# A change to a kernel

A Trainium2 kernel in raw Bass. Each change is traced through the code before it is run; then its result is given, and at the end why.

## The inputs

From the reference program:

~~~python
kernel_name = 'mk_adj_ffn_d1_adj_r2_f91e2a'
~~~

The reference program's inputs, by name, type and shape:

~~~text
x: float32 [64, 128, 384]
adj: float32 [64, 128, 128]
L0_gnn_Wq: float32 [384, 384]
L0_gnn_Wk: float32 [384, 384]
L0_gnn_Wv: float32 [384, 384]
L0_gnn_bv: float32 [384]
L0_gnn_Wo: float32 [384, 384]
L0_gnn_bo: float32 [384]
L0_ffn_router_w: float32 [4, 384]
L0_ffn_router_b: float32 [4]
L0_ffn_w1: float32 [4, 384, 768]
L0_ffn_b1: float32 [4, 768]
L0_ffn_w2: float32 [4, 768, 384]
L0_ffn_b2: float32 [4, 384]
L0_ffn_ln_g: float32 [384]
L0_ffn_ln_b: float32 [384]
~~~

## The kernel

This version passes the check below. Parts that the changes do not touch are left out, as marked.

~~~python
from contextlib import ExitStack
import concourse.bass as bass
from concourse import mybir
F32 = mybir.dt.float32
F32R = mybir.dt.float32r
I32 = mybir.dt.int32
ALU = mybir.AluOpType
ACT = mybir.ActivationFunctionType
AX = mybir.AxisListType
P = 128
BANK = 512
EPS = 1e-5
LOWEST = -3.4028234e38
# ... lines 14 to 17 left out
def reached(engine, semaphore, count):
    if not isinstance(count, int) or count > 0:
        engine.wait_ge(semaphore, count)
def gnn_moe_kernel(nc, x, adj, Wq, Wk, Wv, bv, Wo, bo, router_w, router_b, w1, b1, w2, b2, ln_g, ln_b, out):
    B, N, D = x.shape
    E, _, F = w1.shape
    HEAD = 32
    HEADS = D // HEAD
    DC = D // P
    FC = F // P
    QUAD = P // HEAD
    PAIRS = B // 2
    K = 2
    SCALE = float(D) ** -0.5
    PTC = HEADS * N // BANK
    HPB = BANK // N
    HALF = F // 2
# ... lines 35 to 41 stand in the diff
    w1h_dram = nc.dram_tensor("w1h_scratch", (E, P, DC, F), F32, kind="Internal").ap()
    w2_dram = nc.dram_tensor("w2_scratch", (2, E, P, FC, D), F32, kind="Internal").ap()
    ut_dram = nc.dram_tensor("ut_scratch", (B, P, 2, DC, N), F32, kind="Internal").ap()
    with ExitStack() as ctx:
# ... lines 46 to 49 left out
        def sem(name):
            return ctx.enter_context(nc.semaphore(name))
# ... lines 52 to 64 left out
        w1_lo = sb("w1_lo", [P, E, DC, F], F32R)
# ... lines 66 to 83 left out
        att = [sb(f"att{g}", [P, HEADS, N], F32, s1) for g in range(2)]
        fold = sb("fold", [P, HEADS, N // 2], F32, s1)
        prob = [sb(f"prob{g}", [P, HEADS, N], F32, s1) for g in range(2)]
        v_sb = [[sb(f"v_sb{p}{g}", [P, D], F32, s1) for g in range(2)] for p in range(2)]
        pt = [sb(f"pt{c}", [P, BANK], F32, s1) for c in range(PTC)]
        inv_t = sb("inv_t", [P, DC, N], F32, s1)
        inv_sum = [sb("inv_sum0", [P, HEADS, HEAD], F32, s1)]
# ... lines 91 to 97 left out
        inv_sum.append(sb("inv_sum1", [P, HEADS, HEAD], F32, s1))
        part = sb("part", [P, HEADS, FOLDED + 1], F32, s1)
        neg_max = [sb(f"neg_max{g}", [P, HEADS], F32, s1) for g in range(2)]
        row_sum = [sb(f"row_sum{g}", [P, HEADS], F32, s1) for g in range(2)]
        folded = sb("folded", [P, HEADS], F32, s1)
        pad = sb("pad", [P, HEADS], F32, s1)
        guarded = sb("guarded", [P, HEADS], F32, s1)
        inverse_sum = sb("inverse_sum", [P, HEADS], F32, s1)
# ... lines 106 to 115 left out
        rw_t = sb("rw_t", [P, DC, E], F32, s1)
        rw_wide = sb("rw_wide", [P, DC, E, P], F32, s1)
        rb_wide = sb("rb_wide", [P, E], F32, s1)
        e_wide = sb("e_wide", [P, E], F32, s1)
        e_less = sb("e_less", [P, E], F32, s1)
        logit = sb("logit", [P, ROUTED, E], F32, s1)
        hit = sb("hit", [P, ROUTED, E], F32, s1)
        top = sb("top", [P, K, ROUTED], F32, s1)
        top_e = sb("top_e", [P, K, ROUTED], F32, s1)
        g_tmp = sb("g_tmp", [P, 2, ROUTED], F32, s1)
        factor = sb("factor", [P, 2, K, ROUTED], F32, s1)
        s1.close()
        w1_hi = sb("w1_hi", [P, E, DC, F], F32R)
        b1_wide = sb("b1_wide", [P, E, 2, HALF])
        b2_wide = sb("b2_wide", [P, E, D])
        ut_in = [sb(f"ut_in{m}", [P, 2, DC, N], F32R) for m in range(2)]
        w2_lo = sb("w2_lo", [P, E, FC, D], F32R)
        w2_hi = sb("w2_hi", [P, E, FC, D], F32R)
# ... lines 134 to 136 left out
        at_hi = sb("at_hi", [P, FC, N], F32R)
        at_lo = sb("at_lo", [P, FC, N], F32R)
# ... lines 139 to 142 left out
        bank = [ps(f"bank{i}", [P, BANK]) for i in range(8)]
# ... lines 144 to 150 left out
        xu_stored = [[sem(f"xu_stored{p}{g}") for g in range(2)] for p in range(2)]
        ut_stored = [sem(f"ut_stored{g}") for g in range(2)]
        st1_done, mv1_ready = sem("st1_done"), sem("mv1_ready")
        rs1_eps, rs1_root, rs1_ready, xn_done = sem("rs1_eps"), sem("rs1_root"), sem("rs1_ready"), sem("xn_done")
        xt_mm, xt_hi_done, xt_lo_done = sem("xt_mm"), sem("xt_hi_done"), sem("xt_lo_done")
        qk_mm, qk_done = sem("qk_mm"), sem("qk_done")
        v_mm, v_done = sem("v_mm"), sem("v_done")
        s_mm, max_done, exp_done = sem("s_mm"), sem("max_done"), sem("exp_done")
        fold_done, extreme_done, folded_done = sem("fold_done"), sem("extreme_done"), sem("folded_done")
        pad_done, guard_done, inv12_done, inv_done = sem("pad_done"), sem("guard_done"), sem("inv12_done"), sem("inv_done")
        pt_mm, pt_act, pt_vec = sem("pt_mm"), sem("pt_act"), sem("pt_vec")
        in_mm, inv_taken = sem("in_mm"), sem("inv_taken")
        o_mm, ot_done, ot_hi_done, ot_lo_done = sem("o_mm"), sem("ot_done"), sem("ot_hi_done"), sem("ot_lo_done")
        wo_mm, xbo_done, x1_done = sem("wo_mm"), sem("xbo_done"), sem("x1_done")
        st2_done, mv2_ready = sem("st2_done"), sem("mv2_ready")
# ... lines 166 to 172 stand in the diff
        lo_stored = [sem(f"lo_stored{p}") for p in range(3)]
        wide_loaded, ln_loaded = sem("wide_loaded"), sem("ln_loaded")
        xz_loaded = [sem(f"xz_loaded{m}") for m in range(4)]
        ut_loaded = [sem(f"ut_loaded{m}") for m in range(2)]
# ... lines 177 to 199 left out
        def expert_steps(engine, step):
            for b in range(4):
                step(b, b % 4, b // 4)
            engine.wait_ge(routed, 2)
            with engine.Fori(1, B // 4 - 1) as i:
                for m in range(4):
                    step(i * 4 + m, m, i)
            for b in range(B - 4, B + 2):
                step(b, b % 4, b // 4)
        def reached_before(engine, semaphore, count):
            reached(engine, semaphore, count)
            if not isinstance(count, int):
                engine.sem_inc(passed, 1)
        def piece(h):
            return h - FIRST if 0 <= h - FIRST < 2 * PIECES else None
        def piece_tiles(j):
            if j < PIECES:
                e, c, s = j // FC, j % FC // 2, j % 2
                return w1_lo[:, e, c, s * HALF:(s + 1) * HALF], stage_hi[j % 3][:]
            return stage_lo[j % 3][:], stage_hi[j % 3][:]
        def graph(b, ahead):
            return not isinstance(b, int) or 0 <= b + ahead < B
        def flat(v):
            return v.rearrange("p c n -> p (c n)")
        hid_ps, at_ps, y_ps = bank[0:2], bank[2:4], bank[4:6]
        @block.sync
        def _(sp):
# ... lines 227 to 240 left out
            sp.dma_start(bv_wide[:], bv.rearrange("(o d) -> o d", o=1).partition_broadcast(P)).then_inc(bv_loaded, 16)
            load_projection(3)
            for t in range(2):
                load_adj(t)
                load_residual(t)
            sp.dma_start(bo_wide[:], bo.rearrange("(o d) -> o d", o=1).partition_broadcast(P)).then_inc(small_loaded, 16)
# ... lines 247 to 254 stand in the diff
                sp.dma_start(stage_lo[j % 3][:].bitcast(F32), w2[e, c * P:(c + 1) * P, :]).then_inc(piece_loaded[j % 3], 16)
            def store_piece(j):
                sp.wait_ge(piece_lo, j + 1)
                if j < PIECES:
                    e, c, s = j // FC, j % FC // 2, j % 2
                    sp.dma_start(w1h_dram[e, :, c, s * HALF:(s + 1) * HALF], stage_hi[j % 3][:].bitcast(F32)).then_inc(hi_stored[j % 3], 16)
                else:
# ... lines 262 to 317 stand in the diff
                    reached(sp, xn_done, 2 * (t + 2) + 2)
                    load_x(t + 4)
                if piece(h - 1) is not None:
# ... lines 321 to 327 stand in the diff
                    sp.dma_start(xu_dram[n], xu[slot(n)][:, n % 2]).then_inc(xu_stored[slot(n)][n % 2], 16)
                    reached(sp, ut_lo_done, n + 1)
                    sp.dma_start(ut_dram[n], ut_out[n % 2][:].bitcast(F32)).then_inc(ut_stored[n % 2], 16)
                if h % 2 == 0 and 2 <= t < PAIRS:
                    for g in range(2):
                        sp.wait_ge(xu_stored[t % 2][g], 16 * (t // 2))
# ... lines 334 to 337 left out
            for g in range(2):
                for p in range(2):
                    sp.wait_ge(xu_stored[p][g], 16 * (B // 4))
                sp.wait_ge(ut_stored[g], 16 * (B // 2))
            def one(tensor, b):
                return tensor[b] if isinstance(b, int) else tensor[bass.ds(b, 1)].rearrange("o n d -> (o n) d")
            def load_xz(b, m):
                source = xu_dram[b] if isinstance(b, int) else xu_dram[bass.ds(b, 1)].rearrange("o n s d -> (o n) s d")
# ... lines 346 to 351 stand in the diff
                    load_ut(b + 2, m)
            def send(b, m):
                reached(sp, out_ready, b + 1)
# ... lines 355 to 358 left out
            def load_rest():
                sp.wait_ge(routed, 2)
                load_xz(2, 2)
                load_xz(3, 3)
                sp.dma_start(lng_wide[:], ln_g.rearrange("(o d) -> o d", o=1).partition_broadcast(P)).then_inc(ln_loaded, 16)
                sp.dma_start(lnb_wide[:], ln_b.rearrange("(o d) -> o d", o=1).partition_broadcast(P)).then_inc(ln_loaded, 16)
            def expert_step(b, m, lap):
                finish(b, m)
                if isinstance(b, int) and b == 0:
# ... lines 368 to 376 left out
        def _(pe):
# ... lines 378 to 383 left out
            def transpose_weights(m):
                pe.wait_ge(w_loaded[m], 16)
                for dc in range(DC):
# ... lines 387 to 389 left out
                    for oc in range(DC):
                        last = nc.tensor.transpose(bank[n % 4][:, oc * P:(oc + 1) * P],
                                                   w_raw[m][:, oc, dc * P:(dc + 1) * P], ident[:])
                    last.then_inc(wt_mm, 1)
            def scores(n):
                p, cols = slot(n), slice((n % 2) * N, (n % 2 + 1) * N)
# ... lines 396 to 399 left out
                reached(pe, pooled_done, n - 3)
                for c in range(DC):
                    for r in range(QUAD):
                        rows = slice(HEAD * r, HEAD * (r + 1))
                        last = nc.tensor.matmul(bank[r][:, c * N:(c + 1) * N], q_t[p][rows, c, cols], k_t[p][rows, c, cols],
                                                start=True, stop=True)
                last.then_inc(s_mm, 1)
            def project_qk(h):
# ... lines 408 to 412 left out
                reached(pe, ot_done, h - 1)
                reached(pe, inv_taken, h - 1)
                for oc in range(DC):
                    acc = bank[4 + oc // 2][:, (oc % 2) * 2 * N:(oc % 2 + 1) * 2 * N]
                    last = split_product(acc, [(wt_hi[m][:, c, oc * P:(oc + 1) * P], wt_lo[m][:, c, oc * P:(oc + 1) * P]) for c in range(DC)],
                                         [(xt_hi[t % 2][:, c, :], xt_lo[t % 2][:, c, :]) for c in range(DC)])
                    if oc > 0:
                        last.then_inc(qk_mm, 1)
            def project_v(n):
                p, cols = slot(n), slice((n % 2) * N, (n % 2 + 1) * N)
                if n == 0:
                    pe.wait_ge(wt_lo_done, 3 * DC)
                reached(pe, xt_lo_done, n + 1)
                reached(pe, v_done, n)
                split_product(bank[7][:, 0:D], [(xt_hi[p][:, c, cols], xt_lo[p][:, c, cols]) for c in range(DC)],
                              [(wt_hi[2][:, c, :], wt_lo[2][:, c, :]) for c in range(DC)]).then_inc(v_mm, 1)
            def project_o(n):
                reached(pe, ot_lo_done, n + 1)
                reached(pe, xt_lo_done, min(n + 7, B))
                g = n % 2
                split_product(bank[6][:, 0:D], [(ot_hi[g][:, c, :], ot_lo[g][:, c, :]) for c in range(DC)],
                              [(wt_hi[3][:, c, :], wt_lo[3][:, c, :]) for c in range(DC)]).then_inc(wo_mm, 1)
            def transpose_probs(n, c):
                reached(pe, exp_done, HEADS * n + HPB * (c + 1))
# ... lines 437 to 441 left out
                for i in range(HPB):
                    last = nc.tensor.transpose(bank[c][:, i * N:(i + 1) * N], prob[n % 2][:, c * HPB + i, :], ident[:])
                last.then_inc(pt_mm, 1)
            def spread_inverse(n):
# ... lines 446 to 448 left out
                for c in range(DC):
                    last = nc.tensor.transpose(bank[5][:, c * N:(c + 1) * N], inv_sum[n % 2][:, QUAD * c:QUAD * (c + 1)].rearrange("p h d -> p (h d)"), ident[:])
                last.then_inc(in_mm, 1)
            def attend(n):
# ... lines 453 to 455 left out
                reached(pe, v_done, n + 1)
                reached(pe, qk_done, qk_count(n + 1))
                reached(pe, ot_done, n)
                for c in range(DC):
                    for r in range(QUAD):
                        hh, head = r * DC + c, QUAD * c + r
                        last = nc.tensor.matmul(bank[4][HEAD * r:HEAD * (r + 1), c * N:(c + 1) * N], v_sb[p][g][:, head * HEAD:(head + 1) * HEAD],
                                                pt[hh // HPB][:, (hh % HPB) * N:(hh % HPB + 1) * N], start=True, stop=True)
                last.then_inc(o_mm, 1)
            def transpose_u(n):
                reached(pe, u_done, n + 1)
                reached(pe, max_done, QUAD * min(n + 4, B))
                reached(pe, pooled_done, n)
                for c in range(DC):
                    last = nc.tensor.transpose(bank[3][:, c * N:(c + 1) * N], xu[slot(n)][:, n % 2, 1, c * P:(c + 1) * P], ident[:])
                last.then_inc(ut_mm, 1)
            def transpose_x(n):
                reached(pe, xn_done, n + 1)
                reached(pe, xt_lo_done, n)
                reached(pe, x1_done, n - 6)
                for c in range(DC):
                    last = nc.tensor.transpose(bank[6][:, c * N:(c + 1) * N], xn[n % 2][:, c * P:(c + 1) * P], ident[:])
                last.then_inc(xt_mm, 1)
            def logits(half):
                graphs = slice(half * ROUTED, (half + 1) * ROUTED)
                pe.wait_ge(pooled_done, (half + 1) * ROUTED)
                pe.wait_ge(const_ready, 2)
                reached(pe, routed, half)
                for e in range(E):
                    for c in range(DC):
                        last = nc.tensor.matmul(bank[7][:, D + e * ROUTED:D + (e + 1) * ROUTED], rw_wide[:, c, e, :], pooled[:, graphs, c],
                                                start=c == 0, stop=c == DC - 1)
                last.then_inc(logit_mm, 1)
            pe.wait_ge(ident_ready, 2)
            transpose_weights(0)
            for h in STEPS:
# ... lines 492 to 504 left out
                if has(h - 1):
                    transpose_probs(h - 1, 2)
                if has(h - 1):
# ... lines 508 to 514 stand in the diff
                if has(h + 5):
                    transpose_x(h + 5)
                if h == -4:
                    transpose_weights(1)
# ... lines 519 to 525 stand in the diff
            pe.wait_ge(pt_act, 2 * B)
            pe.wait_ge(pt_vec, B)
            pe.wait_ge(ot_done, B)
            pe.wait_ge(inv_taken, B)
            def choice(b, k):
                i = b * K + k
                cell = expert[0:1].rearrange("p b k -> p (b k)")
                cell = cell[:, i:i + 1] if isinstance(i, int) else cell[:, bass.ds(i, 1)]
                return pe.value_load(cell, min_val=0, max_val=E - 1)
            def transpose_act(b, k):
                i = b * K + k
                reached(pe, at_lo_done, 2 * i)
                for c in range(FC):
# ... lines 539 to 543 left out
            def first_layer(b, k, m, lap, e):
                i = b * K + k
                reached(pe, ut_loaded[m % 2], 16 * (2 * lap + m // 2 + 1))
                for s in range(2):
                    reached(pe, hid_done, 2 * i + s - 1)
                    last = split_product(hid_ps[s][:, 0:HALF], [(ut_in[m % 2][:, 0, c, :], ut_in[m % 2][:, 1, c, :]) for c in range(DC)],
                                         [tuple(w[:].rearrange("p e c f -> p (e c f)")[:, bass.ds(e * (DC * F) + (c * F + s * HALF), HALF)]
                                                for w in (w1_hi, w1_lo)) for c in range(DC)])
                last.then_inc(h_mm, 1)
            def second_layer(b, k, m, e):
# ... lines 554 to 556 left out
                for s in range(2):
                    reached(pe, at_lo_done, 2 * i + s + 1)
                    chunks = range(s * DC, (s + 1) * DC)
                    last = split_product(y_ps[m % 2][:, 0:D], [(at_hi[:, c, :], at_lo[:, c, :]) for c in chunks],
                                         [tuple(w[:].rearrange("p e c d -> p (e c d)")[:, bass.ds(e * (FC * D) + c * D, D)]
                                                for w in (w2_hi, w2_lo)) for c in chunks],
                                         start=k == 0 and s == 0, stop=k == K - 1 and s == 1)
                last.then_inc(y_mm, 1)
            def expert_step(b, m, lap):
                for k in range(K):
                    first_e = choice(b, k) if graph(b, 0) else None
                    if graph(b, -1):
                        second_e = choice(b - 1, k)
# ... lines 570 to 575 stand in the diff
                        second_layer(b - 1, k, m - 1, second_e)
            expert_steps(pe, expert_step)
        @block.scalar
        def _(act):
            def round_weights(m):
                for n in range(m * DC, (m + 1) * DC):
                    act.wait_ge(wt_mm, n + 1)
                    nc.scalar.activation(wt_hi[m][:, n % DC, :], bank[n % 4][:, 0:D], ACT.Copy).then_inc(wt_hi_done, 1)
            def round_o(n):
                g = n % 2
                reached(act, ot_done, n + 1)
                reached(act, wo_mm, n - 1)
                reached(act, ot_lo_done, n - 1)
                nc.scalar.activation(flat(ot_hi[g][:]), flat(ot[g][:]), ACT.Copy).then_inc(ot_hi_done, 1)
            def round_x(n):
                p, cols = slot(n), slice((n % 2) * N, (n % 2 + 1) * N)
                reached(act, xt_mm, n + 1)
                nc.scalar.activation(xt_hi[p][:, :, cols], bank[6][:, 0:D].rearrange("p (c n) -> p c n", c=DC), ACT.Copy).then_inc(xt_hi_done, 1)
            def exps(n, quadrants):
                g = n % 2
                for r in quadrants:
                    reached(act, max_done, QUAD * n + r + 1)
                    if r == 0:
                        reached(act, pt_mm, PTC * (n - 1))
                        reached(act, guard_done, n - 1)
                    for c in range(DC):
                        hh, head = r * DC + c, QUAD * c + r
                        nc.scalar.activation(prob[g][:, hh, :], att[g][:, head, :], ACT.Exp, bias=neg_max[g][:, head:head + 1], scale=-1.0,
                                             accum_out=row_sum[g][:, head:head + 1]).then_inc(exp_done, 1)
# ... lines 605 to 609 left out
            def take_qk(h):
                m, p = h % 2, slot(h + 2)
                to, scale = (q_t[p], SCALE) if m == 0 else (k_t[p], 1.0)
                reached(act, qk_mm, 2 * (h + 2) + 1)
                nc.scalar.activation(to[:, 0:2, :], bank[4][:].rearrange("p (c n) -> p c n", c=2), ACT.Copy, scale=scale).then_inc(qk_done, 1)
                reached(act, qk_mm, 2 * (h + 2) + 2)
                nc.scalar.activation(to[:, 2, :], bank[5][:, 0:2 * N], ACT.Copy, scale=scale).then_inc(qk_done, 1)
            def take_probs(n, c):
                reached(act, pt_mm, PTC * n + c + 1)
                nc.scalar.activation(pt[c][:], bank[c][:], ACT.Copy).then_inc(pt_act, 1)
            def round_u(n):
                g = n % 2
                reached(act, ut_mm, n + 1)
                reached(act, ut_stored[g], 16 * (n // 2))
                nc.scalar.activation(flat(ut_out[g][:, 0]), bank[3][:, 0:D], ACT.Copy).then_inc(ut_hi_done, 1)
            def take_inverse(n):
                reached(act, in_mm, n + 1)
                reached(act, ot_done, n)
                nc.scalar.activation(flat(inv_t[:]), bank[5][:, 0:D], ACT.Copy).then_inc(inv_taken, 1)
            def normalise_x(n):
                g = n % 2
                reached(act, rs1_ready, n + 1)
                reached(act, xt_mm, n - 1)
                nc.scalar.activation(xn[g][:], x_in[slot(n)][:, g, :], ACT.Identity, bias=shift1[g][:], scale=rs1[g][:]).then_inc(xn_done, 1)
# ... lines 634 to 648 stand in the diff
                    nc.scalar.preload_act_table(ACT.Gelu)
                if has(h + 4):
                    round_x(h + 4)
                if h == -3:
# ... lines 653 to 669 stand in the diff
                    take_inverse(h - 1)
                if has(h + 5):
                    normalise_x(h + 5)
                if h == -5:
                    round_weights(0)
                if h == -3:
                    round_weights(2)
                if h == -2:
# ... lines 678 to 683 stand in the diff
                    act.wait_ge(xu_stored[p][g], 16 * (B // 4))
                act.wait_ge(ut_stored[g], 16 * (B // 2))
            def choice(b, k):
                i = b * K + k
                cell = expert[0:1].rearrange("p b k -> p (b k)")
                cell = cell[:, i:i + 1] if isinstance(i, int) else cell[:, bass.ds(i, 1)]
                return act.value_load(cell, min_val=0, max_val=E - 1)
# ... lines 691 to 721 left out
            def invert(b, k, e):
# ... lines 723 to 726 left out
                    act.wait_ge(miss_done, i + 1)
                    nc.scalar.activation(miss2[:], half_t[:], ACT.Square, scale=-1.0, bias=one_col[:]).then_inc(miss2_done, 1)
                with act.Else():
# ... lines 730 to 738 stand in the diff
                    if k == 0 and graph(b, -1):
                        split_act_hi(b - 1, 1, m - 1)
                    if k == 1 and graph(b, 0):
# ... lines 742 to 746 left out
        def _(pool):
# ... lines 748 to 753 left out
            for e in range(E):
                nc.gpsimd.memset(e_wide[:, e:e + 1], float(e))
                last = nc.gpsimd.memset(e_less[:, e:e + 1], float(e - E))
# ... lines 757 to 761 left out
            def rest_of_o(n):
                g = n % 2
                reached(pool, ot_hi_done, n + 1)
                reached(pool, wo_mm, n - 1)
                nc.gpsimd.tensor_tensor(flat(ot_lo[g][:]), flat(ot[g][:]), flat(ot_hi[g][:]).bitcast(F32), ALU.subtract).then_inc(ot_lo_done, 1)
            def root1(n):
                g = n % 2
                reached(pool, mv1_ready, n + 1)
                reached(pool, xn_done, n - 1)
                nc.gpsimd.tensor_scalar(rs1[g][:], mv1[g][:, 1:2], EPS, None, ALU.add).then_inc(rs1_eps, 1)
# ... lines 772 to 774 left out
                nc.gpsimd.tensor_scalar(shift1[g][:], mv1[g][:, 0:1], rs1[g][:], -1.0, ALU.mult, ALU.mult).then_inc(rs1_ready, 1)
            def root2(n):
# ... lines 777 to 779 left out
                nc.gpsimd.tensor_scalar(rs2[g][:], mv2[g][:, 1:2], EPS, None, ALU.add).then_inc(rs2_eps, 1)
# ... lines 781 to 783 left out
                nc.gpsimd.tensor_scalar(shift2[g][:], mv2[g][:, 0:1], rs2[g][:], -1.0, ALU.mult, ALU.mult).then_inc(rs2_ready, 1)
            def fold_scores(n):
# ... lines 786 to 788 left out
                nc.gpsimd.tensor_scalar(part[:, :, FOLDED], neg_max[g][:], -1.0, None, ALU.mult).then_inc(extreme_done, 1)
                width = N // 2
                nc.gpsimd.tensor_tensor(fold[:], att[g][:, :, 0:width], att[g][:, :, width:N], ALU.add).then_inc(fold_done, 1)
                for level in range(1, FOLDS):
                    pool.wait_ge(fold_done, FOLDS * n + level)
                    width //= 2
                    to = part if level == FOLDS - 1 else fold
                    nc.gpsimd.tensor_tensor(to[:, :, 0:width], fold[:, :, 0:width], fold[:, :, width:2 * width], ALU.add).then_inc(fold_done, 1)
            def guard_sums(n):
                reached(pool, folded_done, n + 1)
                nc.gpsimd.tensor_scalar(pad[:], folded[:], 0.0, HUGE, ALU.is_equal, ALU.mult).then_inc(pad_done, 1)
# ... lines 800 to 802 left out
                nc.gpsimd.tensor_tensor(guarded[:], pad[:], row_sum[n % 2][:], ALU.add).then_inc(guard_done, 1)
            def add_output_bias(n):
                p, g = slot(n), n % 2
                reached(pool, xu_loaded[p], 16 * (pair(n) // 2 + 1))
                nc.gpsimd.tensor_tensor(xu[p][:, g, 0, :], xu[p][:, g, 0, :], bo_wide[:], ALU.add).then_inc(xbo_done, 1)
# ... lines 808 to 822 left out
            pool.wait_ge(routed, 1)
            def expert_step(b, m, lap):
                if graph(b, -2):
# ... lines 826 to 830 left out
                    nc.gpsimd.tensor_scalar(rs_z[:], mv_z[:, 1:2], EPS, None, ALU.add).then_inc(rs_z_eps, 1)
# ... lines 832 to 834 left out
                    nc.gpsimd.tensor_tensor(z, z, lng_wide[:], ALU.mult).then_inc(zg_done, 1)
                    reached(pool, zg_done, b - 1)
                    nc.gpsimd.tensor_tensor(z, z, x1, ALU.add).then_inc(zx_done, 1)
                    reached(pool, zx_done, b - 1)
                    nc.gpsimd.tensor_tensor(z, z, lnb_wide[:], ALU.add).then_inc(out_ready, 1)
            expert_steps(pool, expert_step)
        @block.vector
        def _(dve):
# ... lines 843 to 867 left out
            def greatest_part(n):
                reached(dve, fold_done, FOLDS * (n + 1))
# ... lines 870 to 872 left out
            def invert_sums(n):
# ... lines 874 to 877 left out
                nc.vector.tensor_reduce(inv_sum[g][:], inverse_sum[:].rearrange("p (h o i) -> p h o i", o=1, i=1).to_broadcast([P, HEADS, HEAD, 1]),
                                        AX.X, ALU.max).then_inc(inv_done, 1)
            def residual(n):
                p, g = slot(n), n % 2
                reached(dve, wo_mm, n + 1)
                reached(dve, xbo_done, n + 1)
                nc.vector.tensor_tensor(xu[p][:, g, 0, :], bank[6][:, 0:D], xu[p][:, g, 0, :], ALU.add).then_inc(x1_done, 1)
# ... lines 885 to 889 left out
            def take_probs(n):
                c = PTC - 1
                reached(dve, pt_mm, PTC * n + c + 1)
                nc.vector.tensor_copy(pt[c][:], bank[c][:]).then_inc(pt_vec, 1)
            def rest_of_u(n):
                g = n % 2
                reached(dve, ut_hi_done, n + 1)
                nc.vector.tensor_tensor(flat(ut_out[g][:, 1]), bank[3][:, 0:D], flat(ut_out[g][:, 0]).bitcast(F32), ALU.subtract).then_inc(ut_lo_done, 1)
# ... lines 898 to 904 left out
            def sum_nodes(n):
                nc.vector.tensor_reduce(pooled[:, n, :], bank[3][:, 0:D].rearrange("p (c n) -> p c n", c=DC), AX.X, ALU.add).then_inc(pooled_done, 1)
            def divide(n):
                g = n % 2
                reached(dve, o_mm, n + 1)
                reached(dve, inv_taken, n + 1)
                reached(dve, ot_lo_done, n - 1)
                nc.vector.tensor_tensor(flat(ot[g][:]), bank[4][:, 0:D], flat(inv_t[:]), ALU.mult).then_inc(ot_done, 1)
            def take_v(n):
                if n == 0:
                    dve.wait_ge(bv_loaded, 16)
                reached(dve, v_mm, n + 1)
                nc.vector.tensor_tensor(v_sb[slot(n)][n % 2][:], bank[7][:, 0:D], bv_wide[:], ALU.add).then_inc(v_done, 1)
# ... lines 918 to 922 left out
            def chained(instruction):
                steps[0] += 1
                instruction.then_inc(route_step, 1)
                dve.wait_ge(route_step, steps[0])
            def over_experts(v):
# ... lines 928 to 958 stand in the diff
                if h == 2:
                    dve.wait_ge(small_loaded, 16 * (2 + DC))
                    nc.vector.tensor_scalar(rw_wide[:].rearrange("p c e n -> p (c e) n"),
                                            rw_t[:].rearrange("p c (e o) -> p (c e) o", o=1).to_broadcast([P, DC * E, P]),
                                            1.0 / N, None, ALU.mult).then_inc(const_ready, 1)
# ... lines 964 to 982 left out
                if h == -2:
                    rest_of_weights(3)
                if has(h - 3):
# ... lines 986 to 1007 stand in the diff
                cell = cell[:, i:i + 1] if isinstance(i, int) else cell[:, bass.ds(i, 1)]
                return dve.value_load(cell, min_val=0, max_val=E - 1)
            def split_act_lo(b, k, m):
                i = b * K + k
                col = (m * K + k) % 4
                for s in range(2):
                    reached(dve, at_hi_done, 2 * i + s + 1)
                    nc.vector.scalar_tensor_tensor(out=flat(at_lo[:, s * DC:(s + 1) * DC, :]), in0=at_ps[s][:, 0:HALF],
                                                   scalar=gate_col[:, col, 1:2], in1=flat(at_hi[:, s * DC:(s + 1) * DC, :]).bitcast(F32),
                                                   op0=ALU.mult, op1=ALU.subtract).then_inc(at_lo_done, 1)
            def take_hidden(b, k, m, lap, e):
# ... lines 1019 to 1021 left out
                g = g[:, 2 * i:2 * i + 2] if isinstance(i, int) else g[:, bass.ds(i * 2, 2)]
                nc.vector.tensor_copy(gate_col[:, col, :], g).then_inc(gate_copied, 1)
                reached(dve, h_mm, i + 1)
                for s in range(2):
                    nc.vector.tensor_tensor(hid[k][:, s], hid_ps[s][:, 0:HALF],
                                            b1_wide[:].rearrange("p e s f -> p (e s f)")[:, bass.ds(e * F + s * HALF, HALF)],
                                            ALU.add).then_inc(hid_done, 1)
            def add_output_bias(b, k, m, lap, e):
# ... lines 1030 to 1035 left out
                nc.vector.scalar_tensor_tensor(out=z, in0=b2_wide[:].rearrange("p e d -> p (e d)")[:, bass.ds(e * D, D)],
                                               scalar=gate_col[:, col, 0:1], in1=z, op0=ALU.mult, op1=ALU.add).then_inc(bias_done, 1)
            def activate_first(b, k, e):
                i = b * K + k
                with dve.If(e == SILU):
                    for s in range(2):
                        dve.wait_ge(tanh_done, 2 * i + s + 1)
                        nc.vector.scalar_tensor_tensor(out=hid[k][:, s], in0=half_t[:, s], scalar=1.0, in1=hid[k][:, s],
                                                       op0=ALU.add, op1=ALU.mult).then_inc(a_ready[k], 1)
                with dve.Else():
                    dve.nop()
            def activate_second(b, k, e):
                i = b * K + k
                with dve.If(e == MISH):
                    dve.wait_ge(seed_done, i + 1)
                    nc.vector.scalar_tensor_tensor(out=half_t[:], in0=half_t[:], scalar=1.0, in1=inverse[:],
                                                   op0=ALU.add, op1=ALU.mult).then_inc(miss_done, 1)
                    dve.wait_ge(miss_done, i + 1)
                    nc.vector.scalar_tensor_tensor(out=inverse[:], in0=half_t[:], scalar=2.0, in1=inverse[:],
                                                   op0=ALU.subtract, op1=ALU.mult).then_inc(newton_done, 1)
                    dve.wait_ge(newton_done, i + 1)
                    dve.wait_ge(miss2_done, i + 1)
                    nc.vector.scalar_tensor_tensor(out=inverse[:], in0=miss2[:], scalar=1.0, in1=inverse[:],
                                                   op0=ALU.add, op1=ALU.mult).then_inc(inverse_done, 1)
                    dve.wait_ge(inverse_done, i + 1)
                    for s in range(2):
                        nc.vector.scalar_tensor_tensor(out=hid[k][:, s], in0=inverse[:, s], scalar=0.5, in1=hid[k][:, s],
                                                       op0=ALU.add, op1=ALU.mult).then_inc(a_ready[k], 1)
# ... lines 1064 to 1067 left out
            def add_experts(b, m):
# ... lines 1069 to 1071 left out
                nc.vector.tensor_tensor(z, y_ps[m % 2][:, 0:D], z, ALU.add).then_inc(z_added, 1)
# ... lines 1073 to 1076 left out
            def normalise_z(b, m):
                z = xz[m][:, 1, :]
                reached(dve, rs_z_ready, b + 1)
                nc.vector.tensor_scalar(z, z, mv_z[:, 0:1], rs_z[:], ALU.subtract, ALU.mult).then_inc(zn_done, 1)
            def expert_step(b, m, lap):
                for k in range(K):
                    if graph(b, 0):
                        if isinstance(b, int) and b == 0 and k == 0:
                            dve.wait_ge(wide_loaded, 32)
# ... lines 1086 to 1091 left out
                        add_output_bias(b, k, m, lap, e)
                    if k == 0 and graph(b, -1):
                        split_act_lo(b - 1, 1, m - 1)
                    if k == 1 and graph(b, 0):
# ... lines 1096 to 1104 stand in the diff
            expert_steps(dve, expert_step)
_INS = ["x", "adj", "L0_gnn_Wq", "L0_gnn_Wk", "L0_gnn_Wv", "L0_gnn_bv", "L0_gnn_Wo", "L0_gnn_bo", "L0_ffn_router_w",
        "L0_ffn_router_b", "L0_ffn_w1", "L0_ffn_b1", "L0_ffn_w2", "L0_ffn_b2", "L0_ffn_ln_g", "L0_ffn_ln_b"]
def kernel(**inputs):
# ... lines 1109 to 1121 left out
~~~

## The check

Each version is built for the chip and then run in the instruction-level simulator with its race detector on. The run must end, and the outputs must be finite and agree with the reference within bounds. A version can fail by a data race, a semaphore race, a deadlock, NaN or inf, wrong values, a read of memory that it has not written, or a refusal by the build. The simulator fills memory that was never written with NaN and refuses most reads of bytes that still belong to an earlier tile.

## Change 1, to the kernel above

~~~diff
--- before.py
+++ after.py
@@ -35,7 +35,7 @@
     FOLDS = 3
     ROUTED = B // 2
     PIECES = E * FC
-    FIRST = 4
+    FIRST = 5
     FOLDED = N >> FOLDS
     assert FC == 2 * DC and HALF == D and N == P and D % P == 0 and F % P == 0 and HALF <= BANK and B % 4 == 0 and QUAD * DC == HEADS
     xu_dram = nc.dram_tensor("xu_scratch", (B, N, 2, D), F32, kind="Internal").ap()
@@ -166,7 +166,7 @@
         rs2_eps, rs2_root, rs2_ready, u_done = sem("rs2_eps"), sem("rs2_root"), sem("rs2_ready"), sem("u_done")
         ut_mm, ut_hi_done, ut_lo_done, pooled_done = sem("ut_mm"), sem("ut_hi_done"), sem("ut_lo_done"), sem("pooled_done")
         logit_mm, route_step, gap_done, tanh_gap, routed = sem("logit_mm"), sem("route_step"), sem("gap_done"), sem("tanh_gap"), sem("routed")
-        w1_loaded, w1h_loaded, w2_loaded = sem("w1_loaded"), sem("w1h_loaded"), sem("w2_loaded")
+        w1_loaded, w1h_loaded, w2_loaded = [sem(f"w1_loaded{e}") for e in range(E)], sem("w1h_loaded"), sem("w2_loaded")
         piece_loaded = [sem(f"piece_loaded{p}") for p in range(3)]
         piece_hi, piece_lo = sem("piece_hi"), sem("piece_lo")
         hi_stored = [sem(f"hi_stored{p}") for p in range(3)]
@@ -247,8 +247,8 @@
             sp.dma_start(rb_wide[:], router_b.rearrange("(o d) -> o d", o=1).partition_broadcast(P)).then_inc(small_loaded, 16)
             for c in range(DC):
                 sp.dma_start(rw_t[:, c, :], router_w[:, c * P:(c + 1) * P].rearrange("e p -> p e"), allow_slow_non_contiguous=True).then_inc(small_loaded, 16)
-            for e in range(E):
-                sp.dma_start(w1_lo[:, e].bitcast(F32), w1[e].rearrange("(c p) f -> p c f", p=P)).then_inc(w1_loaded, 16)
+            def load_w1(e):
+                sp.dma_start(w1_lo[:, e].bitcast(F32), w1[e].rearrange("(c p) f -> p c f", p=P)).then_inc(w1_loaded[e], 16)
             def load_piece(j):
                 e, c = (j - PIECES) // FC, (j - PIECES) % FC
                 reached(sp, lo_stored[j % 3], 16 * ((j - PIECES) // 3))
@@ -262,56 +262,9 @@
                     e, c = (j - PIECES) // FC, (j - PIECES) % FC
                     sp.dma_start(w2_dram[1, e, :, c], stage_hi[j % 3][:].bitcast(F32)).then_inc(hi_stored[j % 3], 16)
                     sp.dma_start(w2_dram[0, e, :, c], stage_lo[j % 3][:].bitcast(F32)).then_inc(lo_stored[j % 3], 16)
-            def load_w1_hi(e):
-                sp.dma_start(w1_hi[:, e].bitcast(F32), w1h_dram[e]).then_inc(w1h_loaded, 16)
-            def load_w2(half, e):
-                sp.dma_start((w2_lo, w2_hi)[half][:, e].bitcast(F32), w2_dram[half, e]).then_inc(w2_loaded, 16)
             def load_ut(b, m):
                 source = ut_dram[b] if isinstance(b, int) else ut_dram[bass.ds(b, 1)].rearrange("o p s c n -> (o p) s c n")
                 sp.dma_start(ut_in[m % 2][:].bitcast(F32), source).then_inc(ut_loaded[m % 2], 16)
-            def load_early(h):
-                if h == FIRST + 2 * PIECES + 2:
-                    for p in range(3):
-                        sp.wait_ge(hi_stored[p], 16 * (2 * PIECES // 3))
-                        sp.wait_ge(lo_stored[p], 16 * (PIECES // 3))
-                    load_w1_hi(0)
-                if h == B - 2:
-                    sp.wait_ge(qk_mm, 2 * B)
-                    load_w1_hi(1)
-                    load_w1_hi(2)
-                    sp.wait_ge(v_mm, B)
-                    load_w1_hi(3)
-                    sp.dma_start(b1_wide[:].rearrange("p e s f -> p (e s f)"), b1.rearrange("(o e) f -> o (e f)", o=1).partition_broadcast(P)).then_inc(wide_loaded, 16)
-                    sp.wait_ge(xn_done, B)
-                    sp.dma_start(b2_wide[:].rearrange("p e d -> p (e d)"), b2.rearrange("(o e) d -> o (e d)", o=1).partition_broadcast(P)).then_inc(wide_loaded, 16)
-                    sp.wait_ge(xt_mm, B)
-                    sp.wait_ge(ut_stored[0], 16)
-                    load_ut(0, 0)
-                if h == B - 1:
-                    sp.wait_ge(s_mm, B)
-                    load_w2(0, 0)
-                    sp.wait_ge(exp_done, HEADS * (B - 1))
-                    sp.wait_ge(fold_done, FOLDS * (B - 1))
-                    load_w2(0, 1)
-                if h == B:
-                    sp.wait_ge(exp_done, HEADS * B)
-                    sp.wait_ge(fold_done, FOLDS * B)
-                    load_w2(0, 2)
-                if h == B + 1:
-                    sp.wait_ge(pt_mm, PTC * B)
-                    load_w2(0, 3)
-                    sp.wait_ge(o_mm, B)
-                    load_w2(1, 0)
-                    sp.wait_ge(ot_done, B)
-                    load_w2(1, 1)
-                    sp.wait_ge(v_done, B)
-                    sp.wait_ge(xbo_done, B)
-                    sp.wait_ge(ut_stored[1], 16)
-                    load_ut(1, 1)
-                if h == B + 2:
-                    sp.wait_ge(wo_mm, B)
-                    load_w2(1, 2)
-                    load_w2(1, 3)
             for h in STEPS:
                 t = h // 2
                 if h % 2 == 1 and 2 <= t + 4 < PAIRS:
@@ -321,7 +274,8 @@
                     store_piece(piece(h - 1))
                 if piece(h + 1) is not None and piece(h + 1) >= PIECES:
                     load_piece(piece(h + 1))
-                load_early(h)
+                if 1 <= h <= E:
+                    load_w1(h - 1)
                 n = h - 3
                 if has(n):
                     reached(sp, u_done, n + 1)
@@ -346,6 +300,10 @@
                 sp.dma_start(xz[m][:], source).then_inc(xz_loaded[m], 16)
             load_xz(0, 0)
             load_xz(1, 1)
+            sp.wait_ge(xbo_done, B)
+            sp.wait_ge(v_done, B)
+            load_ut(0, 0)
+            load_ut(1, 1)
             def finish(b, m):
                 if graph(b, 2):
                     reached(sp, h_mm, K * (b + 1))
@@ -508,7 +466,7 @@
                     spread_inverse(h - 1)
                 if has(h + 2):
                     project_v(h + 2)
-                if h == ROUTED + 4:
+                if h == B - 11:
                     logits(0)
                 if has(h - 1):
                     attend(h - 1)
@@ -519,7 +477,7 @@
                     transpose_weights(2)
                 if h == -2:
                     transpose_weights(3)
-            logits(1)
+            pe.wait_ge(pooled_done, B)
             pe.wait_ge(routed, 1)
             pe.wait_ge(w1h_loaded, 16 * E)
             pe.wait_ge(piece_lo, PIECES)
@@ -570,6 +528,8 @@
                         transpose_act(b - 1, k)
                     if graph(b, 0):
                         first_layer(b, k, m, lap, first_e)
+                    if isinstance(b, int) and b == 0 and k == 1:
+                        logits(1)
                     if graph(b, -1):
                         if isinstance(b, int) and b == 1 and k == 0:
                             pe.wait_ge(w2_loaded, 32 * E)
@@ -634,15 +594,62 @@
             def round_piece(j):
                 raw_piece, rounded = piece_tiles(j)
                 if j < PIECES:
-                    act.wait_ge(w1_loaded, 16 * E)
+                    act.wait_ge(w1_loaded[j // FC], 16)
                 else:
                     act.wait_ge(piece_loaded[j % 3], 16 * ((j - PIECES) // 3 + 1))
                 reached(act, hi_stored[j % 3], 16 * (j // 3))
                 nc.scalar.activation(rounded, raw_piece.bitcast(F32), ACT.Copy).then_inc(piece_hi, 1)
+            def load_w1_hi(e):
+                act.dma_start(w1_hi[:, e].bitcast(F32), w1h_dram[e]).then_inc(w1h_loaded, 16)
+            def load_w2(half, e):
+                act.dma_start((w2_lo, w2_hi)[half][:, e].bitcast(F32), w2_dram[half, e]).then_inc(w2_loaded, 16)
+            def load_under_projections(h):
+                if h == FIRST + 2 * PIECES + 3:
+                    for p in range(3):
+                        act.wait_ge(hi_stored[p], 16 * (2 * PIECES // 3))
+                        act.wait_ge(lo_stored[p], 16 * (PIECES // 3))
+                    load_w1_hi(0)
+                if h == B - 4:
+                    act.wait_ge(xn_done, B)
+                    act.dma_start(b2_wide[:].rearrange("p e d -> p (e d)"), b2.rearrange("(o e) d -> o (e d)", o=1).partition_broadcast(P)).then_inc(wide_loaded, 16)
+                    act.wait_ge(qk_mm, 2 * B - 2)
+                    load_w1_hi(1)
+                if h == B - 3:
+                    act.wait_ge(qk_mm, 2 * B)
+                    load_w1_hi(2)
+            def load_under_values():
+                act.wait_ge(v_mm, B)
+                load_w1_hi(3)
+                act.dma_start(b1_wide[:].rearrange("p e s f -> p (e s f)"), b1.rearrange("(o e) f -> o (e f)", o=1).partition_broadcast(P)).then_inc(wide_loaded, 16)
+            def load_under_scores():
+                act.wait_ge(s_mm, B)
+                load_w2(0, 0)
+                act.wait_ge(exp_done, HEADS * (B - 1))
+                act.wait_ge(fold_done, FOLDS * (B - 1))
+                load_w2(0, 1)
+            def load_under_exps():
+                act.wait_ge(exp_done, HEADS * B)
+                act.wait_ge(fold_done, FOLDS * B)
+                load_w2(0, 2)
+            def load_under_probs():
+                act.wait_ge(pt_mm, PTC * B)
+                load_w2(0, 3)
+            def load_under_attended():
+                act.wait_ge(ot_done, B)
+                load_w2(1, 0)
+                load_w2(1, 1)
+            def load_under_output():
+                act.wait_ge(wo_mm, B)
+                load_w2(1, 2)
+                load_w2(1, 3)
             def tanh_of_gap(half):
                 act.wait_ge(gap_done, half + 1)
                 nc.scalar.activation(g_tmp[:, 1, :], g_tmp[:, 0, :], ACT.Tanh, scale=0.5).then_inc(tanh_gap, 1)
             for h in STEPS:
+                if h == B - 2:
+                    load_under_values()
+                if h == B + 1:
+                    load_under_attended()
                 if has(h - 2):
                     round_o(h - 2)
                 if h == B:
@@ -653,17 +660,24 @@
                     round_weights(1)
                 if piece(h) is not None:
                     round_piece(piece(h))
-                if h == ROUTED + 10:
+                if h == B - 4:
                     tanh_of_gap(0)
                 if has(h):
                     exps(h, (0, 1))
+                if h == B - 1:
+                    load_under_scores()
                 if has(h - 3):
                     normalise_x1(h - 3)
+                if h == B + 2:
+                    load_under_output()
                 if has_qk(h):
                     take_qk(h)
+                    load_under_projections(h)
                 if has(h - 1):
                     take_probs(h - 1, 0)
                     take_probs(h - 1, 1)
+                if h == B:
+                    load_under_probs()
                 if has(h - 3):
                     round_u(h - 3)
                 if has(h - 1):
@@ -678,6 +692,8 @@
                     round_weights(3)
                 if has(h):
                     exps(h, (2, 3))
+                if h == B - 1:
+                    load_under_exps()
             act.wait_ge(routed, 1)
             for g in range(2):
                 for p in range(2):
@@ -730,9 +746,9 @@
                     act.sem_inc(seed_done, 1)
                     act.sem_inc(miss2_done, 1)
             def expert_step(b, m, lap):
-                if isinstance(b, int) and b == 1:
-                    tanh_of_gap(1)
                 for k in range(K):
+                    if isinstance(b, int) and (b, k) == (1, 1):
+                        tanh_of_gap(1)
                     if graph(b, 0):
                         e = choice(b, k)
                         activate(b, k, e)
@@ -928,31 +944,48 @@
                 return v.rearrange("p (b o) -> p b o", o=1).to_broadcast([P, ROUTED, E])
             def over_graphs(v):
                 return v.rearrange("p (o e) -> p o e", o=1).to_broadcast([P, ROUTED, E])
-            def route_choice(half, k):
-                graphs = slice(half * ROUTED, (half + 1) * ROUTED)
+            def route_greatest(half, k):
                 if k == 0:
                     dve.wait_ge(logit_mm, half + 1)
                     chained(nc.vector.tensor_tensor(logit[:], bank[7][:, D:D + E * ROUTED].rearrange("p (e b) -> p b e", e=E), over_graphs(rb_wide[:]), ALU.add))
                 chained(nc.vector.tensor_reduce(top[:, k, :], logit[:], AX.X, ALU.max))
                 chained(nc.vector.tensor_tensor(hit[:], logit[:], over_experts(top[:, k, :]), ALU.is_equal))
                 chained(nc.vector.tensor_tensor(hit[:], hit[:], over_graphs(e_less[:]), ALU.mult))
+            def route_expert(half, k):
+                graphs = slice(half * ROUTED, (half + 1) * ROUTED)
                 chained(nc.vector.tensor_reduce(top_e[:, k, :], hit[:], AX.X, ALU.min))
                 chained(nc.vector.tensor_scalar(top_e[:, k, :], top_e[:, k, :], float(E), None, ALU.add))
                 chained(nc.vector.tensor_copy(expert[:, graphs, k], top_e[:, k, :]))
-                if k == 0:
-                    chained(nc.vector.tensor_tensor(hit[:], over_graphs(e_wide[:]), over_experts(top_e[:, k, :]), ALU.is_equal))
-                    chained(nc.vector.scalar_tensor_tensor(out=logit[:], in0=hit[:], scalar=LOWEST, in1=logit[:], op0=ALU.mult, op1=ALU.add))
-                else:
+                if k == 1:
                     nc.vector.tensor_tensor(g_tmp[:, 0, :], top[:, 1, :], top[:, 0, :], ALU.subtract).then_inc(gap_done, 1)
-            def route_gates(half):
-                graphs = slice(half * ROUTED, (half + 1) * ROUTED)
+            def route_rest():
+                chained(nc.vector.tensor_tensor(hit[:], over_graphs(e_wide[:]), over_experts(top_e[:, 0, :]), ALU.is_equal))
+                chained(nc.vector.scalar_tensor_tensor(out=logit[:], in0=hit[:], scalar=LOWEST, in1=logit[:], op0=ALU.mult, op1=ALU.add))
+            def route_factors():
                 chained(nc.vector.tensor_scalar(factor[:, 0], top_e[:], float(SILU), -0.5, ALU.is_equal, ALU.mult))
                 chained(nc.vector.tensor_scalar(factor[:, 1], top_e[:], float(MISH), -3.0, ALU.is_equal, ALU.mult))
                 chained(nc.vector.scalar_tensor_tensor(out=factor[:, 0], in0=factor[:, 0], scalar=1.0, in1=factor[:, 1], op0=ALU.add, op1=ALU.add))
+            def route_gates(half):
+                graphs = slice(half * ROUTED, (half + 1) * ROUTED)
                 dve.wait_ge(tanh_gap, half + 1)
                 chained(nc.vector.tensor_scalar(gate[:, graphs, 0, 0], g_tmp[:, 1, :], -0.5, 0.5, ALU.mult, ALU.add))
                 chained(nc.vector.tensor_scalar(gate[:, graphs, 1, 0], g_tmp[:, 1, :], 0.5, 0.5, ALU.mult, ALU.add))
                 nc.vector.tensor_tensor(gate[:, graphs, :, 1], gate[:, graphs, :, 0], factor[:, 0].rearrange("p k b -> p b k"), ALU.mult).then_inc(routed, 1)
+            def route_first_half(step):
+                if step == 0:
+                    route_greatest(0, 0)
+                if step == 1:
+                    route_expert(0, 0)
+                if step == 2:
+                    route_rest()
+                if step == 3:
+                    route_greatest(0, 1)
+                if step == 4:
+                    route_expert(0, 1)
+                if step == 5:
+                    route_factors()
+                if step == 6:
+                    route_gates(0)
             for h in STEPS:
                 if h == -4:
                     rest_of_weights(0)
@@ -986,22 +1019,16 @@
                     sum_nodes(h - 3)
                 if piece(h) is not None:
                     rest_of_piece(piece(h))
+                route_first_half(h - (B - 10))
                 if has(h - 1):
                     divide(h - 1)
                 if has(h + 2):
                     take_v(h + 2)
                 if has(h):
                     greatest_part(h)
-                if h == ROUTED + 5:
-                    route_choice(0, 0)
-                if h == ROUTED + 7:
-                    route_choice(0, 1)
-                if h == ROUTED + 12:
-                    route_gates(0)
             dve.wait_ge(routed, 1)
             for g in range(2):
-                for p in range(2):
-                    dve.wait_ge(xu_stored[p][g], 16 * (B // 4))
+                dve.wait_ge(xu_stored[0][g], 16 * (B // 4))
             def choice(b, k):
                 i = b * K + k
                 cell = expert[0:1].rearrange("p b k -> p (b k)")
@@ -1096,9 +1123,15 @@
                         split_act_lo(b, 0, m)
                     if graph(b, 0):
                         activate_second(b, k, e)
-                    if isinstance(b, int) and b == 0:
-                        route_choice(1, k)
-                    if isinstance(b, int) and b == 1 and k == 0:
+                    if isinstance(b, int) and (b, k) == (0, 1):
+                        route_greatest(1, 0)
+                        route_expert(1, 0)
+                    if isinstance(b, int) and (b, k) == (1, 0):
+                        route_rest()
+                        route_greatest(1, 1)
+                        route_expert(1, 1)
+                    if isinstance(b, int) and (b, k) == (1, 1):
+                        route_factors()
                         route_gates(1)
                     if k == 0 and graph(b, -2):
                         normalise_z(b - 2, (m - 2) % 4)
~~~

### Trace

**Step 1, the hunks in order.**
- `FIRST` goes from 4 to 5, so every weight piece moves one step later.
- `w1_loaded` becomes a list of E semaphores.
- SP issues `load_w1(e)` at h = 1..E instead of before the loop.
- `load_early` leaves SP. Its loads of `w1_hi`, `b1_wide`, `b2_wide`, `w2_lo` and `w2_hi` go to the ACT queue. `load_ut(0,0)` and `load_ut(1,1)` go behind `load_xz`.
- PE: `logits(0)` moves to h = B-11. `logits(1)` moves into expert step b=0, k=1 (bank 7, `rw_wide`, `pooled`).
- ACT: `round_piece` waits per expert, and `tanh_of_gap` moves for both halves.
- DVE: routing is split over h = B-10..B-4 and over (0,1), (1,0), (1,1). The wait on `xu_stored[1]` goes.

**Step 2, sizes.** `oc` drives `bank[4 + oc // 2]`, and `take_qk` reads two chunks of bank 4 and one of bank 5, so DC=3, D=384, F=768, FC=6, HEADS=12 and PTC=3. With `expert[0:1]`, E=4 fits `PIECES % 3 == 0`. The slice `bank[7][:, D:D + E * ROUTED]` has 128 columns, so ROUTED is at most 32. The old order put step `FIRST + 2*PIECES + 2` = 54 before B-2. B=64 fits both. The last step with work is h=66.

**Step 3, pieces.** `load_w1(h - 1)` runs at h=1..4. `round_piece(0)` runs at h=5 and waits `w1_loaded[0]` for 16; piece 6 waits `w1_loaded[1]`, piece 23 `w1_loaded[3]`. Each semaphore has one DMA of 16, so no other increment can meet the wait. The last piece, j=47, is rounded at h=52 and stored by SP at h=53. ACT waits at h = 5+48+3 = 56 for `hi_stored` 256 and `lo_stored` 128, which are 16 and 8 stores per slot. That orders every read of `w1h_dram` and `w2_dram` behind its write.

**Step 4, do the early ACT loads overwrite live bytes?** `w1_hi` takes 9216 bytes per expert. Six stage tiles of 1536 make 9216, and a `wt_hi`/`wt_lo` pair is 2×4608 = 9216. The old waits match: expert 0 after the pieces, 1 and 2 after `qk_mm`, 3 after `v_mm`. Now `load_w1_hi(1)` needs only `qk_mm` 126. Each `project_qk` increments twice; h=60 is the last with m=0, and its second increment is 2·62+2 = 126. Query weights are dead there, key weights at 128. The allocation lines are left out, so the pairing is inferred. A layout of all highs and then all lows would have put `wt_hi[2]` under expert 2, which the old order loaded before waiting on `v_mm`.

`b2_wide` (6144) now waits only for `xn_done` B. After `w1_hi` and `b1_wide` (12288, the size of four `xt` tiles) it falls on 6144 bytes, the size of two `x_in` slots. Their last reader is `normalise_x`, counted by `xn_done`.

**Step 5, `w2` targets.** Each load keeps its earlier semaphore: `s_mm` B, then `exp_done` and `fold_done` for B-1 and for B, `pt_mm`, `ot_done`, `wo_mm`. The dropped `o_mm` wait follows from `ot_done`, since `divide` waits `o_mm`. The counts keep their totals: `w2_loaded` 128, `w1h_loaded` 64, `wide_loaded` 32.

**Step 6, can ACT block itself?**
- h=60: `xn_done` 64 comes from ACT's own step 58, and `qk_mm` 126 was just waited for in `take_qk`.
- h=62: `v_mm` 64 is `project_v(63)` at PE step 61, whose printed inputs come from ACT steps up to 61.
- h=63: `fold_done` 189 is graph 62. `greatest_part(h)` at DVE step h needs that step's folds, so Pool folds at its own step.
- End of h=63: graph 63's folds need the maxima, and ACT has issued all its exps.
- h=64: `pt_mm` 192 is PE's third transpose.
- h=65: `ot_done` 64 needs `take_inverse(63)`, issued at ACT step 64.
- h=66: `normalise_x1(63)` already depends on the output projection.

No printed line closes a cycle. Some PE and Pool step orders are left out.

**Step 7, routing half 0.** `logits(0)` at h=53 waits `pooled_done` 32. DVE reads bank 7 at h=54. The half-0 sequence keeps its old order: greatest, expert, rest, greatest, expert, factors, gates, all chained except the gap write and the final gate write. Gap comes at h=58; ACT's tanh at h=60 precedes exps and DVE's gates at h=60. `project_v` writes columns 0..383 while DVE reads 384..511, disjoint bytes. The Trainium skill's PSUM page calls one bank and quadrant shared by two engines a collision even so. In the passing version `logits(0)` followed `project_v(38)` with no wait for `take_v(38)`, so that overlap was open there as well, and the check accepted it.

**Step 8, routing half 1.** PE issues `logits(1)` after `first_layer(0,1)`, which needs `hid_done` 1 and 2 from DVE (0,0). DVE at (0,1) first needs `split_act_lo(0,0)`, hence `transpose_act(0,0)` at PE step (1,0). PE reaches that without needing DVE's routing, because experts for graphs 0..31 are known. ACT at (1,1) waits `gap_done` 2, given at the end of DVE (1,0), whose needs lie in ACT (1,0) and in the `transpose_act(0,1)` of PE (1,1). DVE's gates at (1,1) need `split_act_lo(1,0)`, so `transpose_act(1,0)` at PE (2,0), which stands before `first_layer(2,0)`. SP may sit in `load_rest` on `routed` 2 meanwhile; `load_ut(2,0)` follows `h_mm` 2 and is not needed for that transpose. No cycle.

**Step 9, is `rw_wide` overwritten before `logits(1)` reads it?** It belongs to `s1`, and expert tiles lie over `s1`. Previously PE order put its last read before every `hid` and `at_hi` write. `load_rest` holds `xz[2]`, `xz[3]` and the norm vectors back until `routed` 2, the sign of tiles over the routing buffers, while `load_xz(1,1)` never waited for `logits(1)`. If `xz` follows `at_lo` in allocation, all lower tiles end below `rw_wide`. The lines are left out, so this stays the main residual risk.

**Step 10, the dropped DVE wait.** `take_hidden` writes `hid` only after `h_mm`. That needs `ut_loaded`, whose DMA SP issues after waiting both slots of `xu_stored`, so `hid` and its successors are still ordered. Only the small `gate_col` copy precedes `h_mm`; its address is not printed. `ut_in` is safe too: `v_done` B covers `bv_wide` and, through PE order, `xn`; `xbo_done` B covers `bo_wide`.

**Step 11, weighing.** No fault followed from the printed lines. The riskiest new access is PE's late read of `rw_wide`, closed by inference from `load_rest`'s `sp.wait_ge(routed, 2)`. Next is `load_w1_hi(1)`, closed by `act.wait_ge(qk_mm, 2 * B - 2)`. The forecast is a pass; if it fails, a data race over reused `s1` bytes is the likeliest form.

Verdict before the run: it passes the check (chance of passing: 82 in 100).

### Result

The version failed with a data race.

~~~text
PsumBankConflict: PSUM bank conflict (core 0): DVE READ(bank7) and the earlier PE WRITE(bank7) both use PSUM bank 7, partitions 0-31, and nothing orders them: the earlier instruction is PE instruction #5016 and engine DVE is only synchronized with PE instructions through #5004.
Prior Instruction I-7830 :  PE Matmult out=[dt.float32@bank7_set:[[512, 128], [1, 384]]] in=[dt.float32r@wt_hi2_set+768:[[1152, 128], [1, 384]], dt.float32r@xt_lo0_set+512:[[768, 128], [1, 128]]] start_tensor_calc=False stop_tensor_calc=True tile_size=(128, 128) tile_position=(0, 0)  update:S[v_mm]++1
Current Instruction I-22760 : DVE TensorTensor wait:S[logit_mm]>=1 out=[dt.float32@logit_set:[[128, 128], [1, 128]]] in=[dt.float32@bank7_set+384:[[512, 128], [1, 32], [32, 4]], dt.float32@rb_wide_set:[[4, 128], [0, 32], [1, 4]]] op=AluOpType.add  update:S[route_step]++1
~~~

## Trying a fix

The message sets DVE's first routing read of bank 7, in `route_greatest(0, 0)` at h=54, against PE's `project_v(56)`: element offset 768 is chunk 2 of `wt_hi[2]`, and offset 512 in `xt_lo[0]` is chunk 2 of an even graph. `logit_mm` 1 comes from PE step 53, so it does not order step 54's write. `v_done` 56 releases that write, and DVE gave it at step 53. The change's call before `divide` set this off; the old routing followed `take_v`. Step 7 excused the overlap wrongly: `take_v(38)` followed `divide(35)`, whose `o_mm` 36 comes after `logits(0)`. The read must follow `project_v(56)` and precede `project_v(57)`. Between `divide(53)` and `take_v(56)`, `o_mm` 54 and `v_done` 57 give both. `logits(1)` has no later bank 7 write.

~~~diff
--- before.py
+++ after.py
@@ -1020,7 +1020,7 @@
                 if piece(h) is not None:
                     rest_of_piece(piece(h))
-                route_first_half(h - (B - 10))
                 if has(h - 1):
                     divide(h - 1)
+                route_first_half(h - (B - 10))
                 if has(h + 2):
                     take_v(h + 2)
~~~

`divide(53)` waits for `attend(53)`, which PE issues after `project_v(56)`; `project_v(57)` needs `take_v(56)`, which now follows the bank 7 read. No count or allocation changes. At h=60 `divide(59)` needs ACT's `take_inverse(59)`, issued after `tanh_of_gap(0)`, whose gap was written at h=58, so no cycle appears. The main remaining risk is a fault hidden by the first one, likely in late `rw_wide` reads or the moved loads. Chance of passing: 86 in 100.

The patched version passed the check.

The run confirms the order on both sides of the first routing read; the patched version was not run on a chip. It cures the fault. "The read must follow `project_v(56)`" is too strong: a read before that write, with a wait on PE, would do too. All seven routing pieces now wait behind `divide`, though only the first reads bank 7, so some freedom to overlap is given up. No printed line shows another place to mend.

## Why change 1 failed

The rule, from the Trainium skill's PSUM page and the message, is that two engines may not use one bank and quadrant unordered, even at disjoint columns. A semaphore for the logits orders the read behind their write and PE's earlier ones; it says nothing of the next `project_v`.

In the passing kernel the read stood at the end of step 37, behind `take_v(39)`, which covered the write before it. The write after it, `project_v(40)`, waits for `v_done` 40, which that same `take_v` gave ahead of the read. What held it back was likely `spread_inverse(37)`, which stands before it on PE and transposes the `inv_sum` of `invert_sums(37)`, likely in DVE's step 38; those waits are left out.

A chip would be harmed whenever the accesses coincide: the page measures `PSUM_COLLISION` and wrong read data for TensorE writes against VectorE reads.

The trace in hindsight. Step 7 met the fault and closed it falsely: "so that overlap was open there as well, and the check accepted it". It set the write of `logits(0)` against `take_v(38)`, a different pair, and even that pair was ordered, through `divide(35)`.

The needed question was which `project_v` comes next after the logits, and which wait holds it back from the read. The printed `reached(pe, v_done, n)` is met one DVE step before the moved read.

Step 11's "No fault followed from the printed lines" therefore fails too. Its main risk, the late read of `rw_wide`, was not what the run reported, and the patched version passed with that read where the change put it.

To carry over. When a PSUM read or write moves to another step, find the other engines' accesses to that bank and quadrant on both sides of it, reads and disjoint columns included, and name what orders each one against the moved access; an order that came only from the old position does not move with it.
